# A change to a kernel

A Trainium2 kernel in Tile. Each change is traced through the code before it is run; then its result is given, and at the end why.

## The inputs

The reference program's inputs, by name, type and shape:

~~~text
L0_attn_x: float32 [2, 2048, 256]
L0_attn_lambdas: float32 [6, 1, 1, 256]
L0_attn_k_A: float32 [256, 64]
L0_attn_k_B: float32 [64, 256]
L0_attn_g_A: float32 [256, 128]
L0_attn_g_B: float32 [128, 256]
L0_attn_w_A: float32 [256, 64]
L0_attn_w_B: float32 [64, 256]
L0_attn_w_miu: float32 [1, 1, 256]
L0_attn_a_A: float32 [256, 64]
L0_attn_a_B: float32 [64, 256]
L0_attn_a_time: float32 [1, 1, 256]
L0_attn_x_A: float32 [256, 192]
L0_attn_x_B: float32 [6, 32, 256]
L0_attn_x_miu: float32 [1, 1, 256]
L0_attn_x_time: float32 [4, 64]
L0_attn_gn_gamma: float32 [256]
L0_attn_gn_beta: float32 [256]
L0_attn_rW: float32 [256, 256]
L0_attn_kW: float32 [256, 256]
L0_attn_vW: float32 [256, 256]
L0_attn_oW: float32 [256, 256]
L0_ffn_wi: float32 [1024, 256]
L0_ffn_bi: float32 [1024]
L0_ffn_wo: float32 [256, 1024]
L0_ffn_bo: float32 [256]
L0_ffn_lora_A: float32 [8, 16, 256]
L0_ffn_lora_B: float32 [8, 1024, 16]
L0_ffn_gate_w: float32 [8, 256]
L0_ffn_gate_b: float32 [8]
~~~

## The kernel

This version passes the check below.

~~~python
import math
from contextlib import ExitStack
import concourse.bass as bass
import concourse.tile as tile
from concourse import mybir
from concourse.masks import make_identity
from concourse._compat import with_exitstack
F32 = mybir.dt.float32
U8 = mybir.dt.uint8
AF = mybir.ActivationFunctionType
ALU = mybir.AluOpType
AX = mybir.AxisListType
P = 128
B, T, C = 2, 2048, 256
H, HS = 4, 64
DFF, E, R = 1024, 8, 16
L = 64
SUP = 256
NK = SUP // (B * L)
NCH = SUP // L
LEVELS = [1, 2, 4, 8, 16, 32]
LMAX = LEVELS[-1]
LN_EPS = 1e-5
GN_EPS = 1e-5 * H
DW = 66
LOG_TINY = -87.3365
CV = {"lam": 0, "x_miu": 6, "w_miu": 7, "a_time": 8, "x_time": 9}
@with_exitstack
def timemix_gated_by_lora_experts(ctx: ExitStack, tc: tile.TileContext, a: dict, out: bass.AP):
    nc = tc.nc
    PS = bass.MemoryType.PSUM
    const = ctx.enter_context(tc.tile_pool(name="const", bufs=1))
    wp = ctx.enter_context(tc.tile_pool(name="weights", bufs=1))
    hold = ctx.enter_context(tc.tile_pool(name="hold", bufs=1))
    sb2 = ctx.enter_context(tc.tile_pool(name="sb2", bufs=2))
    sb1 = ctx.enter_context(tc.tile_pool(name="sb1", bufs=1))
    ps_f = ctx.enter_context(tc.tile_pool(name="ps_f", bufs=4, space=PS))
    ps_inv = ctx.enter_context(tc.tile_pool(name="ps_inv", bufs=1, space=PS))
    ps_ch = ctx.enter_context(tc.tile_pool(name="ps_ch", bufs=1, space=PS))
    def psf(name):
        return ps_f.tile([P, 512], F32, tag="f", name=name)
    def t512(tag, name, bufs=None):
        return sb2.tile([P, 2, SUP], F32, tag=tag, name=name, bufs=bufs)
    ctx.enter_context(tc.manual_schedule(engines={mybir.EngineType.PE}))
    columns = [0]
    def matmul(out, lhsT, rhs, **kw):
        n = math.prod(rhs.shape[1:])
        side_by_side = (2 if lhsT.shape[0] <= 64 else 1) * (2 if lhsT.shape[1] <= 64 else 1)
        columns[0] += max(n, lhsT.shape[1]) // side_by_side
        nc.tensor.matmul(out, lhsT, rhs, **kw)
    def transpose(out, in_):
        columns[0] += P // 2
        nc.tensor.transpose(out, in_, ident)
    xin = a["x"].rearrange("(b n k p) c -> b n p k c", b=B, k=NK, p=L)
    xout = out.rearrange("b (n k p) c -> b n p k c", k=NK, p=L)
    NBLK = B * T // SUP
    xs_t = {}
    def half(b):
        return slice(L * b, L * b + L)
    def load_x(i):
        if i < NBLK and i not in xs_t:
            t = sb2.tile([P, NK, C], F32, tag="x", name=f"x{i}", bufs=4)
            for b in range(B):
                nc.sync.dma_start(out=t[half(b)], in_=xin[b, i])
            xs_t[i] = t
    load_x(0)
    cvec = const.tile([P, 2, 10], F32, name="cvec")
    nc.sync.dma_start(out=cvec, in_=a["cvec"].rearrange("(m p) j -> p m j", p=P))
    gateb = const.tile([P, E], F32, name="gateb")
    nc.sync.dma_start(out=gateb, in_=a["gate_b"].partition_broadcast(P))
    def weight(name, rows=P):
        src = a[name]
        k, n = src.shape[0] // rows, src.shape[1]
        t = wp.tile([rows, k, n], F32, name=f"w_{name}")
        nc.sync.dma_start(out=t, in_=src.rearrange("(k p) n -> p k n", p=rows))
        return t
    xA = weight("x_A")
    xB = weight("x_B", 96)
    lgT = weight("lgT")
    wkA = weight("wkA")
    wkB = weight("wkB")
    rWT = weight("rWT")
    kWT = weight("kWT")
    wiT = weight("wiT")
    lBT = weight("lBT")
    load_x(1)
    aA = weight("a_A")
    aB = wp.tile([P, C], F32, name="w_a_B")
    for b in range(2):
        nc.sync.dma_start(out=aB[half(b)], in_=a["a_B"])
    gA = weight("g_A")
    vWT = weight("vWT")
    gB = weight("g_B")
    woT = weight("woT")
    oWT = weight("oWT")
    biT = const.tile([P, DFF // P], F32, name="biT")
    nc.sync.dma_start(out=biT, in_=a["bi"].rearrange("(k p) -> p k", p=P), allow_slow_non_contiguous=True)
    gamma = const.tile([P, C], F32, name="gamma")
    nc.sync.dma_start(out=gamma, in_=a["gn_gamma"].partition_broadcast(P))
    beta = const.tile([P, C], F32, name="beta")
    nc.sync.dma_start(out=beta, in_=a["gn_beta"].partition_broadcast(P))
    bo2 = const.tile([P, C], F32, name="bo2")
    nc.sync.dma_start(out=bo2, in_=a["bo"].partition_broadcast(P))
    nc.vector.tensor_scalar(bo2, bo2, 2.0, None, ALU.mult)
    ident = const.tile([P, P], F32, name="ident")
    make_identity(nc, ident)
    eye = const.tile([P, L], F32, name="eye")
    for b in range(B):
        nc.vector.tensor_copy(eye[half(b)], ident[half(b), half(b)])
    ones = const.tile([P, P], F32, name="ones")
    nc.gpsimd.memset(ones, 1.0)
    lower = const.tile([P, E, E], F32, name="lower")
    nc.gpsimd.memset(lower, 1.0)
    nc.gpsimd.affine_select(out=lower, in_=lower, compare_op=ALU.is_gt, fill=0.0, base=0,
                            pattern=[[1, E], [-1, E]], channel_multiplier=0)
    mask = const.tile([P, len(LEVELS), LMAX], U8, name="mask")
    maskT = const.tile([P, len(LEVELS), LMAX], U8, name="maskT")
    def constants():
        yield "F"
        for t in STbuf:
            nc.gpsimd.memset(t, 0.0)
        for t in Dbuf + M1buf:
            nc.vector.memset(t, 0.0)
            yield "F"
        for m, second in ((mask, 0), (maskT, 1)):
            mf = hold.tile([P, len(LEVELS) * LMAX], F32, name=f"mf{second}")
            nc.gpsimd.memset(mf, 1.0)
            for li, h in enumerate(LEVELS):
                n, lo = LMAX // h, second * h
                for b in range(B):
                    mv = mf[half(b), li * LMAX : (li + 1) * LMAX].rearrange("p (n h) -> p n h", h=h)
                    nc.gpsimd.affine_select(out=mv, in_=mv, compare_op=ALU.is_ge, fill=0.0, base=-lo,
                                            pattern=[[-2 * h, n], [0, h]], channel_multiplier=1)
                    nc.gpsimd.affine_select(out=mv, in_=mv, compare_op=ALU.is_ge, fill=0.0, base=lo + h - 1,
                                            pattern=[[2 * h, n], [0, h]], channel_multiplier=-1)
                if li % 2:
                    yield "F"
            nc.vector.tensor_copy(m, mf.rearrange("p (l c) -> p l c", c=LMAX))
        yield None
    def mask_of(m, li, h, k):
        n = LMAX // h
        v = m[:, li, :].rearrange("p (n h) -> p n h", h=h)
        return v.unsqueeze(1).broadcast_to([P, k, n, h])
    def runs(ap, h, which):
        d = len(ap.shape)
        if d == 2:
            return ap.rearrange("p (n w h) -> p n w h", w=2, h=h)[:, :, which, :]
        return ap.rearrange("p m (n w h) -> p m n w h", w=2, h=h)[:, :, :, which, :]
    xtsel = const.tile([P, 2, H], F32, name="xtsel")
    nc.gpsimd.memset(xtsel, 0.0)
    for c in range(2):
        for par in range(2):
            rows = slice(64 * par, 64 * par + 64)
            nc.vector.tensor_copy(xtsel[rows, c, 2 * c + par : 2 * c + par + 1],
                                  cvec[rows, c, CV["x_time"] : CV["x_time"] + 1])
    def cv(name, c, j=0):
        k = CV[name] + j
        return cvec[:, c, k : k + 1]
    Dbuf = [hold.tile([P, 2, 8 * NK, DW], F32, name=f"D{j}") for j in range(2)]
    M1buf = [hold.tile([P, NK * H, L], F32, name=f"M1_{j}") for j in range(2)]
    STbuf = [hold.tile([P, 2, B, L], F32, name=f"ST_{j}") for j in range(2)]
    first = hold.tile([P, 2, NCH, L], F32, name="first")
    nc.gpsimd.memset(first, 0.0)
    xT_last = [first]
    data = {}
    state = [0]
    count = {"M1": 0}
    def take(bufs, kind):
        count[kind] += 1
        return bufs[count[kind] % len(bufs)]
    def normed(i):
        q = data[i] = {}
        load_x(i + 1)
        xt = q["x"] = xs_t.pop(i)
        st = sb1.tile([P, NK, 6], F32, tag="bst", name=f"bst{i}")
        mv = sb1.tile([P, NK, 2], F32, tag="bmv", name=f"bmv{i}")
        for k in range(NK):
            nc.vector.bn_stats(st[:, k, :], xt[:, k, :])
            nc.vector.bn_aggr(mv[:, k, :], st[:, k, :])
        rstd = sb1.tile([P, NK], F32, tag="rstd", name=f"rstd{i}")
        nc.vector.tensor_scalar(rstd, mv[:, :, 1], LN_EPS, None, ALU.add)
        nc.scalar.activation(rstd, rstd, AF.Sqrt)
        nc.vector.reciprocal(rstd, rstd)
        xn = q["xn"] = sb1.tile([P, 2, SUP], F32, tag="xn", name=f"xn{i}")
        for k in range(NK):
            nc.vector.tensor_scalar(xn[:, k, :], xt[:, k, :], mv[:, k, 0:1], rstd[:, k : k + 1],
                                    ALU.subtract, ALU.mult)
    def turned(i):
        q = data[i]
        xTp = psf(f"xTp{i}").rearrange("p (c t) -> p c t", c=2)
        for c in range(2):
            for k in range(NK):
                transpose(xTp[:, c, k * P : (k + 1) * P], q["xn"][:, k, c * P : (c + 1) * P])
        xT = q["xT"] = sb2.tile([P, 2, SUP], F32, tag="xT", name=f"xT{i}", bufs=3)
        nc.scalar.copy(xT, xTp)
        dx = q["dx"] = sb1.tile([P, 2, SUP], F32, tag="dx", name=f"dx{i}")
        xj = xT.rearrange("p c (j t) -> p c j t", t=L)
        dj = dx.rearrange("p c (j t) -> p c j t", t=L)
        xm_, dm = xT.rearrange("p c (j t) -> p (c j) t", t=L), dx.rearrange("p c (j t) -> p (c j) t", t=L)
        nc.gpsimd.tensor_sub(dm[:, :, 1:], xm_[:, :, 0 : L - 1], xm_[:, :, 1:])
        nc.gpsimd.tensor_sub(dj[:, :, B:, 0:1], xj[:, :, 0 : NCH - B, L - 1 : L], xj[:, :, B:, 0:1])
        before = xT_last[0]
        nc.gpsimd.tensor_sub(dj[:, :, 0:B, 0:1], before[:, :, NCH - B :, L - 1 : L], xj[:, :, 0:B, 0:1])
        xT_last[0] = xj
        xm = q["xm"] = sb1.tile([P, 2, SUP], F32, tag="xm", name=f"xm{i}")
        for c in range(2):
            nc.vector.scalar_tensor_tensor(xm[:, c, :], dx[:, c, :], cv("x_miu", c), xT[:, c, :],
                                           ALU.mult, ALU.add)
    def front(i):
        yield "F"
        if i == 0:
            normed(0)
            turned(0)
        q = data[i]
        xT, xm, dx = q["xT"], q["xm"], q["dx"]
        lgp = psf(f"lgp{i}")[:, : NK * (P + E)].rearrange("p (k r) -> p k r", k=NK)
        for k in range(NK):
            for c in range(2):
                matmul(lgp[:, k, :], xT[:, c, k * P : (k + 1) * P], lgT[:, c, :], start=(c == 0), stop=(c == 1))
        lg = sb1.tile([P, NK, E], F32, tag="lg", name=f"lg{i}")
        nc.vector.tensor_tensor(lg, lgp[:, :, P:], gateb.unsqueeze(1).broadcast_to([P, NK, E]), ALU.add)
        low = q["low"] = sb2.tile([P, NK, P], F32, tag="low", name=f"low{i}")
        nc.scalar.copy(low, lgp[:, :, 0:P])
        yield "F"
        mixp = psf(f"mixp{i}").rearrange("p (m t) -> p m t", m=2)
        for m in range(2):
            for c in range(2):
                matmul(mixp[:96, m, :], xA[:, c, m * 96 : (m + 1) * 96], xm[:, c, :],
                       start=(c == 0), stop=(c == 1))
        mix = sb1.tile([96, 2, SUP], F32, tag="mix", name=f"mix{i}")
        nc.scalar.activation(mix, mixp[:96], AF.Tanh)
        mx = sb1.tile([P, NK], F32, tag="mx", name=f"mx{i}")
        nc.vector.tensor_reduce(mx, lg, AX.X, ALU.max)
        for k in range(NK):
            nc.vector.tensor_scalar(lg[:, k, :], lg[:, k, :], mx[:, k : k + 1], LOG_TINY,
                                    ALU.subtract, ALU.max)
        ex = sb1.tile([P, NK, E], F32, tag="ex", name=f"ex{i}")
        nc.scalar.activation(ex, lg, AF.Exp)
        gt = sb1.tile([P, NK, E, E], F32, tag="gt", name=f"gt{i}")
        ge = sb1.tile([P, NK, E, E], F32, tag="ge", name=f"ge{i}")
        other = lg.unsqueeze(2).broadcast_to([P, NK, E, E])
        own = lg.unsqueeze(3).broadcast_to([P, NK, E, E])
        nc.vector.tensor_tensor(gt, other, own, ALU.is_gt)
        nc.vector.tensor_tensor(ge, other, own, ALU.is_ge)
        nc.vector.tensor_tensor(ge, ge, lower.unsqueeze(1).broadcast_to([P, NK, E, E]), ALU.mult)
        nc.vector.tensor_tensor(gt, gt, ge, ALU.max)
        rank = sb1.tile([P, NK, E], F32, tag="rank", name=f"rank{i}")
        nc.vector.tensor_reduce(rank, gt, AX.X, ALU.add)
        oh = q["oh"] = sb2.tile([P, NK, 2, E], F32, tag="oh", name=f"oh{i}")
        for s in range(2):
            nc.vector.tensor_scalar(oh[:, :, s, :], rank, float(s), None, ALU.is_equal)
        den = sb1.tile([P, NK], F32, tag="den", name=f"den{i}")
        nc.vector.tensor_reduce(den, ex, AX.X, ALU.add)
        nc.vector.reciprocal(den, den)
        nc.vector.scalar_tensor_tensor(ex, rank, 2.0, ex, ALU.is_lt, ALU.mult)
        vsum = q["vsum"] = sb2.tile([P, NK], F32, tag="vsum", name=f"vsum{i}")
        nc.vector.tensor_reduce(vsum, ex, AX.X, ALU.add)
        nc.vector.tensor_tensor(vsum, vsum, den, ALU.mult)
        def mixed(*groups):
            mp = [psf(f"miu{i}_{g}").rearrange("p (c t) -> p c t", c=2) for g in groups]
            for c in range(2):
                for g, p in zip(groups, mp):
                    r0, m = 32 * (g % 3), g // 3
                    matmul(p[:, c, :], xB[r0 : r0 + 32, m, c * P : (c + 1) * P], mix[r0 : r0 + 32, m, :],
                           start=True, stop=True)
            xds = []
            for g, p in zip(groups, mp):
                xd = t512("ta", f"xd{i}_{g}", 6)
                for c in range(2):
                    nc.vector.scalar_tensor_tensor(xd[:, c, :], p[:, c, :], cv("lam", c, g), dx[:, c, :],
                                                   ALU.add, ALU.mult)
                nc.gpsimd.tensor_add(xd, xd, xT)
                xds.append(xd)
            return xds
        def project(w, src, name):
            p = psf(name).rearrange("p (c t) -> p c t", c=2)
            for co in range(2):
                for c in range(2):
                    matmul(p[:, co, :], w[:, c, co * P : (co + 1) * P], src[:, c, :],
                           start=(c == 0), stop=(c == 1))
            return p
        AR = q["AR"] = sb2.tile([P, 2, 516], F32, tag="AR", name=f"AR{i}", bufs=3)
        BK = q["BK"] = sb2.tile([P, 2, 2 * SUP], F32, tag="BK", name=f"BK{i}", bufs=3)
        rv = AR[:, 1, 1:513].rearrange("p (c t) -> p c t", c=2)
        av = AR[:, 0, 0:512].rearrange("p (c t) -> p c t", c=2)
        bv = BK[:, 0, :].rearrange("p (c t) -> p c t", c=2)
        kv = BK[:, 1, :].rearrange("p (c t) -> p c t", c=2)
        yield "M"
        xw, xk = mixed(1, 2)
        yield "M"
        xr, xa = mixed(0, 4)
        yield "F"
        wkp = psf(f"wkp{i}")[:, :SUP]
        for c in range(2):
            for j, src in ((0, xw), (1, xk)):
                matmul(wkp[half(j), :], wkA[:, c, half(j)], src[:, c, :], start=(c == 0), stop=(c == 1))
        wk = sb1.tile([P, SUP], F32, tag="wk", name=f"wk{i}")
        nc.scalar.activation(wk, wkp, AF.Tanh)
        aap = psf(f"aap{i}")[:, :P]
        for c in range(2):
            for j in range(2):
                matmul(aap[half(j), :], aA[:, c, :], xa[:, c, j * P : (j + 1) * P], start=(c == 0), stop=(c == 1))
        aa = sb1.tile([P, P], F32, tag="aa", name=f"aa{i}")
        nc.scalar.copy(aa, aap)
        yield "F"
        nc.scalar.copy(rv, project(rWT, xr, f"rp{i}"))
        yield "F"
        kp = ps_ch.tile([P, 2, 512], F32, tag="ch", name=f"kp{i}")
        for co in range(2):
            for c in range(2):
                matmul(kp[:, co, 0:SUP], kWT[:, c, co * P : (co + 1) * P], xk[:, c, :], start=(c == 0), stop=False)
        zp = psf(f"zp{i}").rearrange("p (c t) -> p c t", c=2)
        for co in range(2):
            for dst, j in ((zp[:, co, :], 0), (kp[:, co, 0:SUP], 1)):
                matmul(dst, wkB[half(j), 0, co * P : (co + 1) * P], wk[half(j), :], start=(j == 0), stop=True)
        agp = [psf(f"agp{i}")[:, 0 : 2 * P].rearrange("p (c t) -> p c t", c=2), kp[:, :, SUP : SUP + P]]
        for co in range(2):
            for j in range(2):
                matmul(agp[j][:, co, :], aB[half(j), co * P : (co + 1) * P], aa[half(j), :], start=True, stop=True)
        kp = kp[:, :, 0:SUP]
        kraw = sb1.tile([P, 2, SUP], F32, tag="kraw", name=f"kraw{i}")
        nc.scalar.copy(kraw, kp)
        ksq = sb1.tile([P, 2, SUP], F32, tag="ksq", name=f"ksq{i}")
        nc.scalar.activation(ksq, kp, AF.Square)
        dec = q["dec"] = sb2.tile([P, 2 * SUP], F32, tag="dec", name=f"dec{i}")
        dec3 = dec.rearrange("p (c t) -> p c t", c=2)
        for co in range(2):
            nc.scalar.activation(dec3[:, co, :], zp[:, co, :], AF.Sigmoid, bias=cv("w_miu", co))
        ag = sb1.tile([P, 2, SUP], F32, tag="ag", name=f"ag{i}")
        for co in range(2):
            for j in range(2):
                nc.scalar.activation(ag[:, co, j * P : (j + 1) * P], agp[j][:, co, :], AF.Sigmoid,
                                     bias=cv("a_time", co))
        nc.gpsimd.tensor_add(ksq[:, 0, :], ksq[:, 0, :], ksq[:, 1, :])
        nc.vector.tensor_scalar(dec, dec, 2.0**-114, math.exp(-0.5), ALU.max, ALU.mult)
        yield "M"
        xg, xv = mixed(5, 3)
        yield "F"
        ssp = psf(f"ssp{i}")[:, :SUP]
        matmul(ssp, ones, ksq[:, 0, :], start=True, stop=True)
        rn = sb1.tile([P, SUP], F32, tag="rn", name=f"rn{i}")
        nc.vector.tensor_scalar(rn, ssp, 1e-24, None, ALU.max)
        nc.vector.reciprocal(rn, rn)
        yield "F"
        ggp = psf(f"ggp{i}")[:, :SUP]
        for c in range(2):
            matmul(ggp, gA[:, c, :], xg[:, c, :], start=(c == 0), stop=(c == 1))
        gg = q["gg"] = sb2.tile([P, SUP], F32, tag="gg", name=f"gg{i}", bufs=3)
        nc.scalar.activation(gg, ggp, AF.Tanh)
        nc.scalar.activation(rn, rn, AF.Sqrt)
        sq = t512("ta", f"sq{i}", 6)
        nc.scalar.activation(sq, dec3, AF.Sqrt)
        kn = t512("ta", f"kn{i}", 6)
        nc.gpsimd.tensor_mul(kn, kraw, rn.unsqueeze(1).broadcast_to([P, 2, SUP]))
        nc.scalar.mul(av, kn, -1.0)
        nc.vector.scalar_tensor_tensor(bv, ag, 2.0, kn, ALU.mult, ALU.mult)
        nc.gpsimd.tensor_mul(kv, kn, sq)
        yield "F"
        vp = psf(f"vp{i}").rearrange("p (k c) -> p k c", k=NK)
        for k in range(NK):
            for c in range(2):
                matmul(vp[:, k, :], xv[:, c, k * P : (k + 1) * P], vWT[:, c, :],
                       start=(c == 0), stop=(c == 1))
        V = q["V"] = sb2.tile([P, NK, C], F32, tag="V", name=f"V{i}", bufs=3)
        nc.scalar.copy(V, vp)
        rk = t512("ta", f"rk{i}", 6)
        nc.gpsimd.tensor_mul(rk, kn, rv)
        if i + 1 < NBLK:
            normed(i + 1)
            yield "F"
            turned(i + 1)
        yield "F"
        bop = psf(f"bop{i}")[:, : NK * H].rearrange("p (k h) -> p k h", h=H)
        for k in range(NK):
            for c in range(2):
                matmul(bop[:, k, :], rk[:, c, k * P : (k + 1) * P], xtsel[:, c, :],
                       start=(c == 0), stop=(c == 1))
        bon = q["bon"] = sb2.tile([P, NK * H], F32, tag="bon", name=f"bon{i}", bufs=3)
        nc.vector.tensor_copy(bon, bop.rearrange("p k h -> p (k h)"))
        yield None
    def levels(i):
        q = data[i]
        AR, BK = q["AR"], q["BK"]
        D = q["D"] = Dbuf[i % 2]
        X = sb1.tile([P, NK * H, L], F32, tag="X", name=f"X{i}")
        Z = q["Z"] = sb2.tile([P, NK * H, L], F32, tag="Z", name=f"Z{i}")
        def blocks():
            for k in range(NK):
                for pair in range(2):
                    for b in range(B):
                        for par in range(2):
                            yield k, pair, b, par, half(par), ((pair * NK + k) * B + b) * L
        def products(li, h):
            levp = [psf(f"lev{i}_{h}_{par}").rearrange("p (m q n h) -> p m q n h", m=4 * NK, q=2, h=h)
                    for par in range(2)]
            for key in range(2):
                for k, pair, b, par, rows, c0 in blocks():
                    matmul(levp[par][half(b), (k * 2 + pair) * 2 + key], BK[rows, key, c0 : c0 + L],
                           runs(AR[rows, :, c0 : c0 + L], h, 1), start=True, stop=True)
            for par in range(2):
                nc.vector.copy_predicated(
                    runs(D[:, par, :, 0:L], h, 1), mask_of(mask, li, h, 8 * NK),
                    levp[par].rearrange("p m q n h -> p (m q) n h"))
        def last_queries():
            lp = [psf(f"last{i}_{par}")[:, 0 : 4 * NK].unsqueeze(2) for par in range(2)]
            for key in range(2):
                for k, pair, b, par, rows, c0 in blocks():
                    matmul(lp[par][half(b), (k * 2 + pair) * 2 + key, :], BK[rows, key, c0 : c0 + L],
                           AR[rows, 1, c0 + L : c0 + L + 1], start=True, stop=True)
            for par in range(2):
                nc.vector.tensor_copy(
                    D[:, par].rearrange("p (m q) v -> p m q v", q=2)[:, :, 1, L : L + 1], lp[par])
        def decay_on(h):
            np_ = SUP // h
            bpv = q["bp"].rearrange("p (n w) -> p n w", w=2)
            first = bpv[:, :, 0:1].unsqueeze(1).broadcast_to([P, 2, np_, h])
            second = bpv[:, :, 1:2].unsqueeze(1).broadcast_to([P, 2, np_, h])
            ka = runs(BK, h, 0)
            nc.gpsimd.tensor_mul(ka, ka, second)
            qa = runs(AR[:, :, 0 : 2 * SUP], h, 1)
            nc.vector.tensor_tensor(qa, qa, first, ALU.mult)
            nbp = sb2.tile([P, np_], F32, tag=f"bp{2 * h}", name=f"bp{i}_{2 * h}", bufs=3 if h == LMAX else 1)
            nc.gpsimd.tensor_mul(nbp, bpv[:, :, 0], bpv[:, :, 1])
            q["bp"] = nbp
        def each():
            for e in range(H):
                for k in range(NK):
                    for b in range(B):
                        yield e, k, b, k * H + e
        def inv_tile(name):
            t = ps_inv.tile([P, NK, 512], F32, tag="inv", name=name).rearrange("p k (e v) -> p (k e) v", e=H)
            return t[:, :, 0:LMAX], t[:, :, LMAX : LMAX + L]
        def by_run(t, h):
            return t.rearrange("p m (n h) -> p m n h", h=h)
        def first_inverse():
            nt = ps_inv.tile([P, 2, 512], F32, tag="inv", name=f"n{i}")[:, :, 0 : NK * 2 * LMAX]
            nt = nt.rearrange("p z (m n) -> p z m n", n=LMAX)
            for k, pair, b, par, rows, c0 in blocks():
                matmul(nt[half(b), par, k * 2 + pair, :], AR[rows, 0, c0 : c0 + L],
                       runs(BK[rows, 0, c0 : c0 + L], 1, 0).squeeze(2), start=True, stop=True)
            for par in range(2):
                xv = X.rearrange("p (m z) (n w) -> p z m n w", z=2, w=2)[:, par, :, :, 0]
                nc.vector.copy_predicated(xv, maskT[:, 0, :].unsqueeze(1).broadcast_to([P, NK * 2, LMAX]),
                                          nt[:, par])
        def transposed(zt):
            for e, k, b, m in each():
                matmul(zt[half(b ^ k), m], X[half(b), m, :], eye[half(b)], start=True, stop=True)
        def inverse1(li, h, m1):
            m1 = by_run(m1, h)
            for e, k, b, m in each():
                matmul(m1[half(b ^ k), m], D[half(b), e % 2, (k * 2 + e // 2) * 4, 0:L],
                       runs(X[half(b), m, :], h, 0), start=True, stop=True)
        def inverse2(li, h, xp):
            xp, M1 = by_run(xp, h), q["M1"]
            for e, k, b, m in each():
                matmul(xp[half(b), m], Z[half(b ^ k), m, :], runs(M1[half(b ^ k), m, :], h, 0),
                       start=True, stop=True)
            nc.vector.copy_predicated(runs(X, h, 0), mask_of(maskT, li, h, NK * H), xp)
        def last_inverse(li, h, zp):
            zp, M1 = by_run(zp, h), q["M1"]
            for e, k, b, m in each():
                matmul(zp[half(b), m], M1[half(b), m, :], runs(Z[half(b), m, :], h, 1),
                       start=True, stop=True)
            nc.vector.copy_predicated(runs(Z, h, 1), mask_of(mask, li, h, NK * H), zp)
        q["bp"] = q["dec"]
        nc.gpsimd.tensor_copy(X, eye.unsqueeze(1).broadcast_to([P, NK * H, L]))
        yield "T"
        products(0, 1)
        first_inverse()
        decay_on(1)
        yield "T"
        products(1, 2)
        decay_on(2)
        zt = inv_tile(f"zt{i}_1")[1]
        transposed(zt)
        nc.scalar.copy(Z, zt)
        for li, h in list(enumerate(LEVELS))[1:]:
            yield "T"
            m1, zt = inv_tile(f"m1p{i}_{h}")
            inverse1(li, h, m1)
            if h > 2:
                transposed(zt)
            M1 = q["M1"] = take(M1buf, "M1")
            nc.scalar.copy(runs(M1, h, 0), by_run(m1, h))
            if h > 2:
                nc.scalar.copy(Z, zt)
            yield "T"
            if h < LMAX:
                products(li + 1, 2 * h)
                decay_on(2 * h)
                inverse2(li, h, inv_tile(f"x{i}_{h}")[0])
            else:
                last_queries()
                lastr = AR[:, 1, 1:513].rearrange("p (m t) -> p m t", t=L)[:, :, L - 1 : L]
                nc.vector.tensor_tensor(lastr, lastr, q["bp"].unsqueeze(2), ALU.mult)
                last_inverse(li, h, inv_tile(f"z{i}_{h}")[0])
        yield None
    def chunks(i):
        q = data[i]
        AR, BK, V, xt = q["AR"], q["BK"], q["V"], q["x"]
        D, Z = q["D"], q["Z"]
        bpk = q["bp"].rearrange("p (a k b) -> p a k b", a=2, k=NK)
        Y = sb1.tile([P, NK, C], F32, tag="Y", name=f"Y{i}")
        YS = t512("tc", f"YS{i}")
        BT = [None] * NK
        def of_head(ap, e):
            return ap[:, e * L : (e + 1) * L]
        def pair_matrix(k, b, par, pair, key, query):
            return D[half(b), par, ((k * 2 + pair) * 2 + key) * 2 + query, query : query + L]
        def ch_tile(name):
            return ps_ch.tile([P, 2, 512], F32, tag="ch", name=name)
        def by_pair(ap):
            return ap.rearrange("p z (a j) -> p z a j", a=2)
        def like(ap):
            return ap.rearrange("p (a z j) -> p z a j", a=2, z=2)
        def keys_by_token(k):
            BTp = psf(f"BTp{i}_{k}").rearrange("p (a y s) -> p a y s", a=2, y=2)
            for pair in range(2):
                c0 = (pair * NK + k) * B * L
                for key in range(2):
                    transpose(BTp[:, pair, key, :], BK[:, key, c0 : c0 + P])
            BT[k] = sb2.tile([P, 2, 2, P], F32, tag="BT", name=f"BT{i}_{k}")
            nc.scalar.copy(BT[k], BTp)
        yield "T"
        rvp = ch_tile(f"rvp{i}")[:, :, 0:C]
        for k in range(NK):
            for e in range(H):
                for b in range(B):
                    matmul(of_head(rvp[half(b ^ k), k], e), pair_matrix(k, b, e % 2, e // 2, 1, 0),
                           of_head(V[half(b), k, :], e), start=True, stop=True)
        RV = sb1.tile([P, NK, C], F32, tag="RV", name=f"RV{i}")
        nc.scalar.copy(RV, rvp)
        for k in range(NK):
            S = STbuf[state[0] % 2]
            Sn = STbuf[(state[0] + 1) % 2]
            state[0] += 1
            yield "T"
            sa = ch_tile(f"sa{i}_{k}")
            for query, flip in ((0, k), (1, 0)):
                dst = by_pair(sa[:, :, query * P : (query + 1) * P])
                for pair in range(2):
                    for b in range(B):
                        for par in range(2):
                            c0 = ((pair * NK + k) * B + b) * L + query
                            matmul(dst[half(b ^ flip), par, pair, :], AR[half(par), query, c0 : c0 + L],
                                   S[half(par), pair, b, :], start=True, stop=True)
            rhs = sb1.tile([P, C], F32, tag="rhs", name=f"rhs{i}_{k}")
            nc.vector.tensor_tensor(like(rhs), by_pair(sa[:, :, 0:P]), like(RV[:, k, :]), ALU.add)
            nc.scalar.copy(like(YS[:, k, :]), by_pair(sa[:, :, P : 2 * P]))
            yield "N"
            keys_by_token(k)
            yield "T"
            up = ch_tile(f"up{i}_{k}")[:, 0, 0:C]
            for e in range(H):
                for b in range(B):
                    matmul(of_head(up[half(b)], e), Z[half(b ^ k), k * H + e, :], of_head(rhs[half(b ^ k)], e),
                           start=True, stop=True)
            U = sb1.tile([P, C], F32, tag="U", name=f"U{i}_{k}")
            nc.scalar.copy(U, up)
            Sd = sb1.tile([P, 2, B, L], F32, tag="Sd", name=f"Sd{i}_{k}")
            nc.gpsimd.tensor_mul(Sd, S, bpk[:, :, k, :].unsqueeze(3).broadcast_to([P, 2, B, L]))
            yield "T"
            uv = ch_tile(f"uv{i}_{k}")
            sp = by_pair(uv[:, :, 0:P])
            for pair in range(2):
                for key, val in ((1, V[:, k, :]), (0, U)):
                    for par in range(2):
                        for b in range(B):
                            matmul(sp[half(par), b, pair, :], BT[k][half(b), pair, key, half(par)],
                                   of_head(val[half(b)], 2 * pair + par), start=(key == 1), stop=(key == 0))
            yp = uv[:, :, P : P + C]
            for e in range(H):
                for key, val in ((1, V[:, k, :]), (0, U)):
                    for b in range(B):
                        matmul(of_head(yp[half(b), b], e), pair_matrix(k, b, e % 2, e // 2, key, 1),
                               of_head(val[half(b)], e), start=(key == 1), stop=(key == 0))
            nc.vector.tensor_tensor(Sn.rearrange("p a b j -> p b a j"), sp, Sd.rearrange("p a b j -> p b a j"), ALU.add)
            for b in range(B):
                nc.scalar.copy(Y[half(b), k, :], yp[half(b), b])
        yield 6
        KH = NK * H
        def heads(t):
            return t.rearrange("p k (h j) -> p (k h) j", j=HS)
        def per_head(t):
            return t.unsqueeze(2).broadcast_to([P, KH, HS])
        nc.gpsimd.tensor_add(Y, Y, YS)
        gmean = sb1.tile([P, KH], F32, tag="gmean", name=f"gmean{i}")
        nc.vector.tensor_reduce(gmean, heads(Y), AX.X, ALU.add)
        nc.vector.tensor_scalar(gmean, gmean, 1.0 / HS, None, ALU.mult)
        nc.vector.tensor_tensor(heads(Y), heads(Y), per_head(gmean), ALU.subtract)
        ysq = t512("tc", f"ysq{i}")
        nc.scalar.activation(ysq, Y, AF.Square)
        yield 7
        gvar = sb1.tile([P, KH], F32, tag="gvar", name=f"gvar{i}")
        nc.vector.tensor_reduce(gvar, heads(ysq), AX.X, ALU.add)
        nc.vector.tensor_scalar(gvar, gvar, 1.0 / HS, GN_EPS, ALU.mult, ALU.add)
        nc.scalar.activation(gvar, gvar, AF.Sqrt)
        nc.vector.reciprocal(gvar, gvar)
        nc.vector.tensor_tensor(heads(Y), heads(Y), per_head(gvar), ALU.mult)
        nc.gpsimd.tensor_mul(Y, Y, gamma.unsqueeze(1).broadcast_to([P, NK, C]))
        nc.gpsimd.tensor_add(Y, Y, beta.unsqueeze(1).broadcast_to([P, NK, C]))
        bonv = t512("tc", f"bonv{i}")
        nc.gpsimd.tensor_mul(heads(bonv), heads(V), per_head(q["bon"]))
        nc.gpsimd.tensor_add(Y, Y, bonv)
        yield 8
        gp = psf(f"gp{i}").rearrange("p (k c) -> p k c", k=NK)
        for k in range(NK):
            matmul(gp[:, k, :], q["gg"][:, k * P : (k + 1) * P], gB[:, 0, :], start=True, stop=True)
        nc.vector.tensor_tensor(Y, Y, gp, ALU.mult)
        yield 9
        ygp = psf(f"ygp{i}").rearrange("p (c t) -> p c t", c=2)
        for c in range(2):
            for k in range(NK):
                transpose(ygp[:, c, k * P : (k + 1) * P], Y[:, k, c * P : (c + 1) * P])
        yg = t512("tc", f"yg{i}")
        nc.scalar.copy(yg, ygp)
        yield 10
        finish_experts(i)
        op = psf(f"op{i}").rearrange("p (k c) -> p k c", k=NK)
        for k in range(NK):
            for c in range(2):
                matmul(op[:, k, :], yg[:, c, k * P : (k + 1) * P], oWT[:, c, :],
                       start=(c == 0), stop=(c == 1))
        gate = q["gate"]
        nc.vector.tensor_tensor(gate, op, gate, ALU.mult)
        nc.gpsimd.tensor_add(xt, xt, gate)
        for b in range(B):
            nc.sync.dma_start(out=xout[b, i], in_=xt[half(b)])
        del data[i]
        yield None
    def experts(i):
        yield "F"
        q = data[i]
        xT, oh, vsum = q["xT"], q["oh"], q["vsum"]
        la = t512("tf", f"la{i}").rearrange("p k (s r) -> p k s r", s=2)
        for s in range(2):
            (nc.vector, nc.gpsimd)[s].tensor_tensor(
                la[:, :, s, :].rearrange("p k (e r) -> p k e r", r=R),
                q["low"].rearrange("p k (e r) -> p k e r", r=R),
                oh[:, :, s, :].unsqueeze(3).broadcast_to([P, NK, E, R]), ALU.mult)
        yield "F"
        latp = psf(f"latp{i}").rearrange("p (s t) -> p s t", s=2)
        for s in range(2):
            for k in range(NK):
                transpose(latp[:, s, k * P : (k + 1) * P], la[:, k, s, :])
        lat = t512("tf", f"lat{i}")
        nc.scalar.copy(lat, latp)
        yield "F"
        hT = sb1.tile([P, DFF // P, SUP], F32, tag="hT", name=f"hT{i}")
        for f in range(DFF // P):
            fc = slice(f * P, (f + 1) * P)
            basep = psf(f"basep{i}_{f}")[:, :SUP]
            for c in range(2):
                matmul(basep, wiT[:, c, fc], xT[:, c, :], start=(c == 0), stop=(c == 1))
            base = sb2.tile([P, SUP], F32, tag="base", name=f"base{i}_{f}")
            nc.scalar.activation(base, basep, AF.Identity, bias=biT[:, f : f + 1])
            yield "F"
            lop = psf(f"lop{i}_{f}").rearrange("p (s t) -> p s t", s=2)
            matmul(lop, lBT[:, 0, fc], lat, start=True, stop=True)
            hs = sb2.tile([P, 2, SUP], F32, tag="hs", name=f"hs{i}_{f}")
            nc.vector.tensor_tensor(hs, lop, base.unsqueeze(1).broadcast_to([P, 2, SUP]), ALU.add)
            nc.scalar.activation(hs, hs, AF.Relu)
            nc.gpsimd.tensor_add(hT[:, f, :], hs[:, 0, :], hs[:, 1, :])
            yield "F"
        gate = q["gate"] = t512("gate", f"gate{i}", 3)
        for k in range(NK):
            fop = psf(f"fop{i}_{k}")[:, :C]
            for f in range(DFF // P):
                matmul(fop, hT[:, f, k * P : (k + 1) * P], woT[:, f, :],
                       start=(f == 0), stop=(f == DFF // P - 1))
            nc.vector.tensor_tensor(gate[:, k, :], fop, bo2, ALU.add)
            yield "F"
        sg = t512("tf", f"sg{i}")
        for k in range(NK):
            nc.scalar.activation(sg[:, k, :], gate[:, k, :], AF.Sigmoid, scale=vsum[:, k : k + 1])
            nc.vector.scalar_tensor_tensor(gate[:, k, :], gate[:, k, :], vsum[:, k : k + 1], sg[:, k, :],
                                           ALU.mult, ALU.mult)
        yield None
    class Part:
        def __init__(self, gen, total):
            self.gen, self.total, self.done = gen, total, 0
            self.kind = next(gen)
        def step(self):
            before = columns[0]
            self.kind = next(self.gen)
            self.done += columns[0] - before
        def live(self):
            return self.kind is not None
        def progress(self):
            return self.done / self.total
    FRONT, EXPERTS, OTHER, TURNS = 8992, 12544, 2304, 12
    ex = [0, None]
    def experts_at():
        return ex[0] + (min(ex[1].progress(), 0.999) if ex[1] else 0.0)
    def experts_step():
        if ex[1] is None:
            ex[1] = Part(experts(ex[0]), EXPERTS)
        ex[1].step()
        if not ex[1].live():
            ex[:] = ex[0] + 1, None
    def experts_ready():
        return ex[0] < NBLK and "vsum" in data.get(ex[0], {})
    def finish_experts(i):
        while ex[0] <= i:
            experts_step()
    def experts_due(w, frac):
        if w < 0:
            return 0.8 * max(0.0, (frac - 0.3) / 0.7)
        return min(NBLK, 0.8 + 0.92 * (w + frac) if w < NBLK else 0.8 + 0.92 * NBLK + frac)
    for w in range(-1, NBLK + 1):
        lv = Part(levels(w), 1) if 0 <= w < NBLK else None
        ch = Part(chunks(w - 1), OTHER) if 0 <= w - 1 else None
        fr = Part(front(w + 1), FRONT) if w + 1 < NBLK else None
        co = Part(constants(), 1) if w < 0 else None
        start = experts_due(w, 0.0)
        share = max(experts_due(w, 1.0) - start, 1e-6)
        total = (FRONT if fr else 0) + share * EXPERTS + (OTHER if ch else 0)
        spent = 0
        for j in range(TURNS):
            for p in (lv, ch):
                if p and p.kind == "T":
                    p.step()
            before = columns[0]
            if fr and fr.kind == "M":
                fr.step()
            while ch and (ch.kind == "N" or isinstance(ch.kind, int) and ch.kind <= j):
                ch.step()
            if co and co.live():
                co.step()
            end, frac = total * (j + 1) / TURNS, (j + 1) / TURNS
            while spent + columns[0] - before < end or j == TURNS - 1:
                ahead = []
                if fr and (fr.kind == "F" or fr.kind == "M" and j == TURNS - 1):
                    ahead.append((fr.progress(), 0, fr.step))
                if experts_ready() and (experts_at() < experts_due(w, frac) - 1e-3 or ahead and j < TURNS - 1):
                    ahead.append(((experts_at() - start) / share, 1, experts_step))
                if not ahead:
                    break
                min(ahead, key=lambda a: a[:2])[2]()
            spent += columns[0] - before
        while ch and ch.live():
            ch.step()
        while co and co.live():
            co.step()
        assert not any(p and p.live() for p in (lv, ch, fr, co))
def kernel(**inputs):
    import numpy as np
    import concourse.bacc as bacc
    from concourse.bass_utils import run_bass_kernel_spmd
    g = {k[3:]: np.asarray(v) for k, v in inputs.items()}
    at = {k[5:]: v for k, v in g.items() if k.startswith("attn_")}
    ff = {k[4:]: v for k, v in g.items() if k.startswith("ffn_")}
    flat = {
        "x": at["x"].reshape(B * T, C),
        "cvec": np.stack([*at["lambdas"].reshape(6, C), at["x_miu"].reshape(C), at["w_miu"].reshape(C),
                          at["a_time"].reshape(C), at["x_time"].reshape(C)], axis=1),
        "x_A": at["x_A"],
        "x_B": at["x_B"].reshape(192, C),
        "rWT": at["rW"].T, "kWT": at["kW"].T, "vWT": at["vW"].T, "oWT": at["oW"].T,
        "wkA": np.concatenate([at["w_A"], at["k_A"]], axis=1),
        "wkB": np.concatenate([at["w_B"], at["k_B"]], axis=0),
        "a_A": at["a_A"], "a_B": at["a_B"], "g_A": at["g_A"], "g_B": at["g_B"],
        "gn_gamma": at["gn_gamma"], "gn_beta": at["gn_beta"],
        "lgT": np.concatenate([ff["lora_A"].reshape(E * R, C), ff["gate_w"]], axis=0).T, "gate_b": ff["gate_b"],
        "lBT": ff["lora_B"].transpose(0, 2, 1).reshape(E * R, DFF),
        "wiT": ff["wi"].T, "bi": ff["bi"], "woT": ff["wo"].T, "bo": ff["bo"],
    }
    nc = bacc.Bacc("TRN2", target_bir_lowering=False, num_devices=1)
    arrays, args = {}, {}
    for name, v in flat.items():
        v = np.ascontiguousarray(v)
        arrays[f"in_{name}"] = v
        args[name] = nc.dram_tensor(f"in_{name}", v.shape, mybir.dt.from_np(v.dtype), kind="ExternalInput").ap()
    out = nc.dram_tensor("out_0", (B, T, C), F32, kind="ExternalOutput").ap()
    with tile.TileContext(nc) as tc:
        timemix_gated_by_lora_experts(tc, args, out)
    r = run_bass_kernel_spmd(nc, [arrays], core_ids=[0])
    return r.results[0]["out_0"]
~~~

## The check

Each version is built for the chip and then run in the instruction-level simulator with its race detector on. The run must end, and the outputs must be finite and agree with the reference within bounds. A version can fail by a data race, a semaphore race, a deadlock, NaN or inf, wrong values, a read of memory that it has not written, or a refusal by the build. The simulator fills memory that was never written with NaN and refuses most reads of bytes that still belong to an earlier tile. Tile gives a tile its slot at its first write; tiles of one tag take their slots in the order in which the code first writes them, while other ready work may be reordered; a deadlock over slots is found when the kernel is built.

## Change 1, to the kernel above

~~~diff
--- before.py
+++ after.py
@@ -41,7 +41,7 @@
         return ps_f.tile([P, 512], F32, tag="f", name=name)
     def t512(tag, name, bufs=None):
         return sb2.tile([P, 2, SUP], F32, tag=tag, name=name, bufs=bufs)
-    ctx.enter_context(tc.manual_schedule(engines={mybir.EngineType.PE}))
+    ctx.enter_context(tc.manual_schedule(engines={mybir.EngineType.PE, mybir.EngineType.DVE}))
     columns = [0]
     def matmul(out, lhsT, rhs, **kw):
         n = math.prod(rhs.shape[1:])
~~~

### Trace

1. The diff has one hunk. `manual_schedule(engines={...PE})` becomes `{PE, DVE}`, so Vector instructions are now held to code order, as TensorE ones were. No shape, index, pool or tag changes. What it touches is every slot hand-over in which a Vector instruction makes the first write or the last read.

2. Rule for the test: a tile takes its slot at its first write, and while all of the tag's slots are held it waits for the last access of an old tile that holds one. If that first write is on DVE and the old tile's last reader is a later DVE instruction in code order, the two wait on each other. Under the old line DVE work could move past a blocked write; now it cannot. So for such a tag code-order liveness must fit `bufs`.

3. Tags inside `front`: `dx(i)` is last read in `mixed(5, 3)`, before `turned(i + 1)` writes the next one. `xn`, `lg`, `rn` and `ag` likewise have their readers before the next writer. These bufs=1 tags close in code order.

4. Tag `x`, bufs=4: where in window w `load_x(w+3)` comes before `chunks(w-1)` stores x(w-1), five tiles are named. The first write is a DMA on sync, which is not manual. The first DVE reader of x(w+3) is `normed(w+3)`, in window w+1, after `chunks(w-1)` has ended. No cycle there.

5. Tags crossing from front to experts with bufs=2: `low`, `oh` and `vsum`. `low` and `oh` are read in the first step of `experts`. `vsum(i)` is read in its last step, by the Sigmoid scale and by DVE `scalar_tensor_tensor(gate..., vsum...)`. `vsum(w+1)` is first written by DVE `tensor_reduce(vsum, ex, ...)` in the second step of front(w+1), and needs the slot of vsum(w-1). Has experts(w-1) ended by then, in code order?

6. Pace: `experts_due(w, 0) = 0.8 + 0.92 w`. Window 1: 1.72, so experts(0) is finished before vsum(2). Window 5: 5.4, so experts(4) is finished. Window 10: 10.0, and if experts(9) stands at 9.999 its progress is negative and wins the `min`, so it finishes before vsum(11). Window 11: start is 10.92, below 11. That is the suspicious place (NBLK = 4096/256 = 16, so it is reached).

7. Column count for experts: latp 4*64 = 256; eight f-steps of 512+512 = 8192; two fop steps of 2048. The sum is 12544. After fop0 the progress is 10496/12544 = 0.837; after fop1 it is 1.0, capped by `min(..., 0.999)`. The sg step adds no columns and is still to come.

8. End of window 10: due is 10.92. At 10.837 a step is owed, giving 10.999, and then the due test is false. Could the `ahead` branch run sg(10)? Its key would be (10.999-10.0)/0.92 = 1.086, which must be below the front's key. Adding up front's columns gives 544+1024+1536+512+256+1024+1024+512+256+256+512+1024+256+512 = 9248 against FRONT 8992, at most 1.03 and dead by then. So front always wins. `finish_experts` in window 10 serves chunks(9) only. The sg step of experts(10) is pending when window 11 opens.

9. Window 11, j=0: total = 8992 + 0.92*12544 + 2304, about 22836, so end is about 1903. Front(12) has key 0 and experts (10.999-10.92)/0.92 = 0.086. Front step one runs lgp, 4*136 = 544 columns, key 0.0605. Spent 544 < 1903. Front again beats 0.086, and its second step emits mixp and the DVE write of vsum(12). Chunks(10), which could call `finish_experts(10)`, does so only at kind 10, so j >= 10.

10. Slots: vsum(10) and vsum(11) hold both. vsum(12)'s `tensor_reduce` waits for the release of vsum(10), whose last reader is the DVE `scalar_tensor_tensor` for sg(10), emitted afterwards. With DVE in code order that reader sits behind the blocked write. Does another engine free it? No: the reader itself is on DVE. The cycle has two members and no timing in it. The old version escaped because the sg step could be scheduled ahead of the write on DVE.

11. Remaining places: same-engine order on DVE adds no race, as dependencies are still tracked. Instructions and operands are the same, so legality and space stay as they were.

12. Weighing: the vsum cycle at block 12 against block 10 holds on every schedule once DVE follows code order, and slot deadlocks are found during the build, before any value is computed. The forecast is a deadlock reported by the build.

Verdict before the run: it deadlocks (chance of passing: 5 in 100).

### Result

The version deadlocked.

~~~text
DeadlockException: Deadlock detected!
Tile X12_13406 (needed by I-13408, InstTensorCopy from kernel.py::466) is waiting for a slot of tag 'X' of pool 'sb1' (bufs=1); all of that tag's slots are held by X11_12308.
Tile x14_13304 (needed by I-13305, InstDMACopy from kernel.py::64) is waiting for a slot of tag 'x' of pool 'sb2' (bufs=4); all of that tag's slots are held by x10_8893, x11_9976, x12_11173, x13_12206.
Tile vsum12_12428 (needed by I-12429, InstTensorReduce from kernel.py::257) is waiting for a slot of tag 'vsum' of pool 'sb2' (bufs=2); all of that tag's slots are held by vsum10_10264, vsum11_11351.
Tile BTp10_0_12525 (needed by I-12526, InstMatmult from kernel.py::53) is waiting for a slot of tag 'f' of pool 'ps_f' (bufs=4); all of that tag's slots are held by lev11_2_0_12433, lev11_2_1_12434, miu12_1_12511, miu12_2_12512.
If the tiles on a line above must be live at the same time, raise bufs= for their tag or give some of them another tag.
  line 775, in kernel: with tile.TileContext(nc) as tc:
~~~

## Trying a fix

Step 10 of the trace found this fault: vsum12, written by the InstTensorReduce, waits while vsum10 and vsum11 hold both slots of tag 'vsum' (bufs=2), and the reader that frees vsum10 comes later on DVE. The tag needs a third slot; manual DVE order stays.

~~~diff
--- before.py
+++ after.py
@@ -254,5 +254,5 @@
         nc.vector.reciprocal(den, den)
         nc.vector.scalar_tensor_tensor(ex, rank, 2.0, ex, ALU.is_lt, ALU.mult)
-        vsum = q["vsum"] = sb2.tile([P, NK], F32, tag="vsum", name=f"vsum{i}")
+        vsum = q["vsum"] = sb2.tile([P, NK], F32, tag="vsum", name=f"vsum{i}", bufs=3)
         nc.vector.tensor_reduce(vsum, ex, AX.X, ALU.add)
         nc.vector.tensor_tensor(vsum, vsum, den, ALU.mult)
~~~

With three slots, vsum(w+1) needs only vsum(w-2), whose experts block was finished by chunks(w-2) in window w-1, so every release precedes the write in code order. This also covers vsum13 against vsum11. The extra slot holds 8 bytes per partition before padding; the tiles total roughly 204 KB against 208 KiB. Tags oh, xT, gate and ta were recounted and close in code order. The remaining risk is a hidden cycle through another engine. Chance of passing: 90 in 100.

The patched version passed the check.

The run confirms that a third `vsum` slot lets the build and the whole check pass, with DVE still in `manual_schedule`; the patched version was not run on a chip. The patch cures the fault for the check. It adds no order and gives up one small SBUF slot.

## Why change 1 failed

The deciding rule is that a fixed engine order cannot pass a write that waits for a slot, so a reader on the same engine that frees the slot has to be emitted first. It comes from the code's `manual_schedule` line and from the failing build. The `vsum` and `sg` lines stand unchanged in the passing kernel; there DVE was free to run the `sg` reader before the write.

On a chip. The build stops while the instructions are being ordered, so no program exists and nothing reaches a chip.

The trace in hindsight. Steps 7 to 9 decided the case and hold on a recount. The `sg` step is still to come when the count stands at 10.999, so it is owed neither at the end of window 10 (due 10.92) nor in the first turn of window 11 (due about 10.997), and front(12) wins the first two choices of window 11. Step 4 cleared tag `x`, and the patched version passed with that tag still at `bufs=4`, so the x14 line was a consequence of the stopped Vector order and not a second shortage. The X12 and BTp10_0 lines also went without a change to their tags.

To carry over. When an engine is added to `manual_schedule`, look at each tag for which an instruction of that engine makes the slot-taking write or waits for it. Check that every instruction of that engine on which the release of the tile `bufs` places back depends, directly or through another engine, is emitted first, including in windows where a trailing step that adds no progress is put off.
